# A change to a kernel

A Trainium2 kernel in raw Bass. Each change is traced through the code before it is run; then its result is given, and at the end why.

## The inputs

The reference program's inputs, by name, type and shape:

~~~text
L0_attn_a_x: float32 [2, 1024, 128]
L0_attn_a_W_qk: float32 [128, 2048]
L0_attn_a_W_out: float32 [1024, 128]
L0_attn_b_W_in: float32 [128, 512]
L0_attn_b_b_in: float32 [512]
L0_attn_b_conv_w: float32 [256, 3]
L0_attn_b_conv_b: float32 [256]
L0_attn_b_W_dt: float32 [256, 64]
L0_attn_b_b_dt: float32 [64]
L0_attn_b_W_B: float32 [256, 64]
L0_attn_b_b_B: float32 [64]
L0_attn_b_W_C: float32 [256, 64]
L0_attn_b_b_C: float32 [64]
L0_attn_b_W_si: float32 [64, 256]
L0_attn_b_b_si: float32 [256]
L0_attn_b_D: float32 [256]
L0_attn_b_W_out: float32 [256, 128]
L0_attn_b_b_out: float32 [128]
L0_ffn_gate_w: float32 [128, 16]
L0_ffn_gate_b: float32 [16]
L0_ffn_shared_wg: float32 [128, 64]
L0_ffn_shared_wu: float32 [128, 64]
L0_ffn_shared_wd: float32 [64, 128]
L0_ffn_experts_wg: float32 [16, 128, 64]
L0_ffn_experts_wu: float32 [16, 128, 64]
L0_ffn_experts_wd: float32 [16, 64, 128]
~~~

## The kernel

This version passes the check below. Parts that the changes do not touch are left out, as marked.

~~~python
from contextlib import ExitStack
import concourse.bass as bass
from concourse import mybir
FP32 = mybir.dt.float32
F32R = mybir.dt.float32r
BF16 = mybir.dt.bfloat16
I32 = mybir.dt.int32
ALU = mybir.AluOpType
ACT = mybir.ActivationFunctionType
AX = mybir.AxisListType
P = 128
BATCH, SEQ, D = 2, 1024, 128
TOKENS = BATCH * SEQ
TILES = TOKENS // P
BANK = 512
GROUPS = TOKENS // BANK
PER = BANK // P
EPS = 1e-5
HEADS, DH = 16, 64
PAIRS = HEADS // 2
QT = SEQ // P
BETA = DH ** -0.5
MASKED = -3.0e38
EXPERTS, INTER = 16, 64
STEPS = EXPERTS // 2 + 1
INNER, STATE, TAPS = 256, 64, 3
def wait(eng, sem, value):
    if not isinstance(value, int) or value > 0:
        eng.wait_ge(sem, value)
def bcast(ap, n):
    return ap.unsqueeze(2).to_broadcast([ap.shape[0], ap.shape[1], n])
class Scope:
    def __init__(self, nc, tag):
        self.nc, self.tag, self.stack = nc, tag, ExitStack()
    def __enter__(self):
        self.stack.__enter__()
        return self
    def __exit__(self, *a):
        return self.stack.__exit__(*a)
    def sb(self, name, shape, dt=FP32):
        return self.stack.enter_context(self.nc.sbuf_tensor(f"{self.tag}_{name}", shape, dt))
    def ps(self, name, n=1):
        banks = [self.stack.enter_context(self.nc.psum_tensor(f"{self.tag}_{name}{i}", [P, BANK], FP32))
                 for i in range(n)]
        return banks if n > 1 else banks[0]
    def sem(self, name):
        return self.stack.enter_context(self.nc.semaphore(f"{self.tag}_{name}"))
def row_statistics(dve, stats, moments, x, small, count, done):
    for t in range(x.shape[1]):
        last = dve.bn_stats(stats[:, t, :], x[:, t, :])
    last.then_inc(small, 1)
    dve.wait_ge(small, count + 1)
    for t in range(x.shape[1]):
        last = dve.bn_aggr(moments[:, t, :], stats[:, t, :])
    last.then_inc(done, 1)
    return count + 1
def scale_rows(dve, out, x, moments, rstd, done):
    for t in range(x.shape[1]):
        last = dve.tensor_scalar(out[:, t, :], x[:, t, :], moments[:, t, 0:1], rstd[:, t:t + 1], ALU.subtract, ALU.mult)
    last.then_inc(done, 1)
def layernorm_transposed(nc, s, k, load, banks, xn, sync_first, vector_first, gpsimd_work):
    EARLY = GROUPS // BATCH
# ... lines 63 to 69 left out
    inverted = s.sem("inverted")
    transposed, high, low = s.sem("transposed"), s.sem("high"), s.sem("low")
    def grp(t, n):
        return t[:, n * PER:(n + 1) * PER, :]
    def cols(t, n):
        return t[:, n * PER:(n + 1) * PER]
    def norm(eng, n):
        eng.wait_ge(inverted, n + 1)
        scale_rows(eng, grp(xn, n), grp(k.x, n), grp(moments, n), cols(rstd, n), normed)
    def turn(pe, n):
        pe.wait_ge(normed, n + 1)
        for j in range(PER):
            last = pe.transpose(tp[n % EARLY][:, j * P:(j + 1) * P], xn[:, n * PER + j, :], k.ident[:, :])
        last.then_inc(transposed, 1)
    def high_part(act, n):
        act.wait_ge(transposed, n + 1)
        act.activation(k.xhi[:, n * BANK:(n + 1) * BANK], tp[n % EARLY][:, :], ACT.Copy).then_inc(high, 1)
    def low_part(dve, n):
        dve.wait_ge(high, n + 1)
        c = slice(n * BANK, (n + 1) * BANK)
        dve.tensor_tensor(k.xlo[:, c], tp[n % EARLY][:, :], k.xhi[:, c].bitcast(FP32), ALU.subtract).then_inc(low, 1)
    with nc.Block() as block:
        @block.sync
        def _(sp):
            load(sp, x_loaded)
            sync_first(sp)
        @block.gpsimd
        def _(pool):
            gpsimd_work(pool)
# ... lines 99 to 101 left out
            def statistics(n):
                dve.wait_ge(x_loaded[n], 16)
                count[0] = row_statistics(dve, grp(stats, n), grp(moments, n), grp(k.x, n), small, count[0], varied)
            def invert(n):
                dve.wait_ge(rooted, n + 1)
                dve.reciprocal(cols(rstd, n), cols(sd, n)).then_inc(inverted, 1)
            for n in range(EARLY):
                statistics(n)
            for n in range(EARLY):
                invert(n)
                norm(dve, n)
            for n in range(EARLY, GROUPS):
                statistics(n)
            vector_first(dve)
            for n in range(EARLY):
                low_part(dve, n)
            for n in range(EARLY, GROUPS):
                invert(n)
        @block.scalar
        def _(act):
            act.wait_ge(k.ident_made, 2)
            for n in range(GROUPS):
                act.wait_ge(varied, n + 1)
                act.activation(cols(sd, n), grp(moments, n)[:, :, 1], ACT.Sqrt, bias=k.eps[:, :]).then_inc(rooted, 1)
            for n in range(EARLY):
                high_part(act, n)
        @block.tensor
        def _(pe):
            for n in range(EARLY):
                turn(pe, n)
    def later(piece):
        def issue(eng):
            for n in range(EARLY, GROUPS):
                piece(eng, n)
        return issue
    return later(norm), later(turn), later(high_part), later(low_part), low
HALF = QT // 2
UNITS = PAIRS * BATCH
SLOTS = [[(0, 0, 4)], [(1, 1, 4), (3, 3, 4)], [(2, 2, 4), (6, 6, 8)], [(0, 4, 8)], [(1, 4, 8)], [(2, 4, 8)],
         [(3, 4, 8)], [(4, 4, 8)], [(5, 5, 8), (7, 7, 8)]]
NSLOT = len(SLOTS)
MAX_FILLS = [[(0, 0, 1, 0), (1, 0, 2, P)], [(3, 0, 4, 0)], [(2, 0, 3, 0)], [(4, 0, 4, 0)], [(5, 0, 4, 0)],
             [(6, 4, 7, 0)], [(6, 0, 4, 0)], [(7, 0, 4, 0)], [(4, 4, 5, 0), (5, 4, 6, P)], [(7, 4, 8, 0)]]
NMAX = len(MAX_FILLS)
BURSTS = [[(0, 0), (1, 0), (2, 0), (1, 1)], [(3, 0), (2, 1)], [(4, 0)], [(5, 0), (6, 0)], [(7, 0), (8, 0), (8, 1)]]
NBURST = len(BURSTS)
ROUNDS = [[("S", 0)], [("S", 1), ("M", 0), ("S", 2), ("M", 1)], [("S", 3), ("M", 2), ("S", 4), ("M", 3), ("M", 4)],
          [("S", 5), ("M", 5), ("S", 6), ("M", 6), ("M", 7)], [("M", 8), ("S", 7), ("M", 9), ("S", 8)]]
FIRST_OF_HALF = {0: 0, 1: 1}
BURST_OF = [max(r for r, b in enumerate(BURSTS) if any(s == slot for s, _ in b)) for slot in range(NSLOT)]
SUM_NEEDS = [1, 0, 1, 2, 4, 2, 5, 6, 7, 8, 8]
NSUM = len(SUM_NEEDS)
HALF_SUMS = [4, NSUM]
SUMMED_AT = [1, 2, 5, 4, 4, 6, 7, 8, 10]
def ring_uses():
    uses = [("K", 0, 0), ("Q", 0, 0), ("T", 0, 0)] + [("M", 0, m) for m in range(NMAX)] + [("K", 1, 0)]
    for unit in range(UNITS):
        more = unit + 1 < UNITS
        for r, row in enumerate(ROUNDS):
            if r == 0 and more:
                uses.append(("T", unit + 1, 0))
            uses += [(what, unit if what == "S" else unit + 1, n) for what, n in row if what == "S" or more]
            if r == 0 and more:
                uses.append(("Q", unit + 1, 0))
            if r == NBURST - 1 and unit + 2 < UNITS:
                uses.append(("K", unit + 2, 0))
    return uses
def attention(nc, k, w_qk, load_x, load_w_out):
    uses = ring_uses()
    number = {use: i for i, use in enumerate(uses)}
    with Scope(nc, "at") as s:
        def two(name, dt=F32R):
            return [s.sb(f"{name}{u}", [P, SEQ], dt) for u in range(2)]
        qh, ql, kh, kl, m_rows = two("qh"), two("ql"), two("kh"), two("kl"), two("m_rows")
        probs = s.sb("probs", [P, 2, NSLOT * BANK])
        sums = k.x[:, :, :].rearrange("p t d -> p (t d)").rearrange("p (l q) -> p l q", l=2)
        k_nat = [s.sb(f"k_nat{u}", [P, QT, P]) for u in range(3)]
        k_t = k.room[:, 0:SEQ]
        w_raw = s.sb("w_raw", [P, 2, P])
        w_hi = [s.sb(f"w_hi{i}", [P, 2, P], F32R) for i in range(2)]
        w_lo = [s.sb(f"w_lo{i}", [P, 2, P], F32R) for i in range(2)]
        inv = [s.sb(f"inv{h}", [P, BANK]) for h in range(2)]
        half_max = s.sb("half_max", [P, 2, QT, 2])
        row_max = s.sb("row_max", [P, 2, DH])
        neg_pick = s.sb("neg_pick", [P, QT])
        ones_r = s.sb("ones_r", [P, P], F32R)
        ones = s.sb("ones", [P, DH])
        eye2, mask2 = s.sb("eye2", [P, 2, P], BF16), s.sb("mask2", [P, 2, P], BF16)
        after_query = s.sb("after_query", [P, BANK])
        ring = [s.stack.enter_context(nc.psum_tensor(f"at_ring{i}", [P, 2, BANK], FP32)) for i in range(3)]
        out_ps, misc = s.ps("out"), s.ps("misc")
        consts, cleared = s.sem("consts"), s.sem("cleared")
        w_loaded, w_split = s.sem("w_loaded"), s.sem("w_split")
# ... lines 195 to 202 left out
        def rows(l):
            return slice(DH * l, DH * l + DH)
        def pair(what, unit, n=0):
            return ring[number[(what, unit, n)] % 3]
        def pair_free(pe, what, unit, n=0):
            at = number[(what, unit, n)] - 3
            if at < 0:
                return
            before, u, m = uses[at]
            if before == "S":
                pe.wait_ge(exp_done, NSLOT * u + m + 1)
# ... lines 214 to 221 left out
        def at_slot(slot, seg=0):
            return slot * BANK + P * sum(b - a for _, a, b in SLOTS[slot][:seg])
        def part(slot, seg, a, b):
            at = at_slot(slot, seg) - P * SLOTS[slot][seg][1]
            return probs[:, :, at + a * P:at + b * P]
        def keys_low(eng, unit):
            eng.wait_ge(hi_done, 2 * unit + 1)
            eng.tensor_tensor(kl[unit % 2][:, :], k_t, kh[unit % 2][:, :].bitcast(FP32), ALU.subtract).then_inc(k_low, 1)
        def load_w(sp, p):
            wait(sp, w_split, 2 * p)
            sp.dma_start(w_raw[:, :, :], wq_view[:, :, p * P:(p + 1) * P]).then_inc(w_loaded, 16)
        def split_w(pool, p):
            pool.wait_ge(w_loaded, 16 * (p + 1))
            wait(pool, proj_ready, 4 * (p - 1))
            pool.tensor_copy(w_hi[p % 2][:, :, :], w_raw[:, :, :]).then_inc(w_split, 1)
            pool.wait_ge(w_split, 2 * p + 1)
            pool.tensor_tensor(w_lo[p % 2][:, :, :], w_raw[:, :, :], w_hi[p % 2][:, :, :].bitcast(FP32),
                               ALU.subtract).then_inc(w_split, 1)
# ... lines 240 to 256 left out
        def clear(dve):
            dve.memset(ones_r[:, :].bitcast(FP32), 1.0).then_inc(cleared, 1)
            dve.memset(ones[:, :], 1.0).then_inc(cleared, 1)
            dve.memset(row_max[:, :, :], 0.0).then_inc(cleared, 1)
            dve.memset(half_max[:, :, :, :], MASKED).then_inc(cleared, 1)
# ... lines 262 to 265 left out
        with nc.Block() as block:
            @block.sync
            def _(sp):
                for p in range(1, PAIRS):
                    load_w(sp, p)
                sp.wait_ge(knat_ps_ready, UNITS)
                sp.wait_ge(k_low, UNITS)
                load_w_out(sp)
            @block.gpsimd
            def _(pool):
                def add_up(unit, n):
# ... lines 277 to 282 left out
                    def add(a, b, left, right):
                        return pool.tensor_tensor(sums[:, :, a * P:b * P], left, right, ALU.add)
                    def more(a, b, slot, seg):
                        return add(a, b, sums[:, :, a * P:b * P], part(slot, seg, a, b))
# ... lines 287 to 304 left out
                    elif n == 9:
                        done = more(5, 8, 8, 0)
                    else:
                        done = more(7, 8, 8, 1)
                    done.then_inc(summed, 1)
# ... lines 310 to 317 left out
            def _(act):
                def keys_high(unit):
                    act.wait_ge(proj_ready, 2 * unit + 1)
                    if unit:
                        act.wait_ge(knat_ps_ready, unit)
                        act.wait_ge(k_low, unit)
                    bank = pair("K", unit)[:, :, :].rearrange("p h c -> p (h c)")
                    act.activation(k_t, bank, ACT.Copy).then_inc(kt_done, 1)
                    act.activation(kh[unit % 2][:, :], bank, ACT.Copy).then_inc(hi_done, 1)
                def queries_high(unit):
                    act.wait_ge(proj_ready, 2 * unit + 2)
                    bank = pair("Q", unit)[:, :, :].rearrange("p h c -> p (h c)")
                    act.activation(qh[unit % 2][:, :], bank, ACT.Copy).then_inc(hi_done, 1)
                def natural_keys(unit):
                    act.wait_ge(knat_ps_ready, unit + 1)
                    for l in range(2):
                        last = act.activation(k_nat[unit % 3][:, :, rows(l)],
                                              pair("T", unit)[:, l, :].rearrange("p (t c) -> p t c", t=QT), ACT.Copy)
                    last.then_inc(knat_done, 1)
                def invert(g, half):
                    n = 2 * g + half
                    act.wait_ge(den_ready, 2 * n + 2)
                    wait(act, out_used, n - 1)
                    act.activation(inv[half][:, :], misc[:, :], ACT.Ln).then_inc(ln_done, 1)
                    act.wait_ge(ln_done, n + 1)
                    act.activation(inv[half][:, :], inv[half][:, :], ACT.Exp, scale=-1.0).then_inc(inv_done, 1)
                def exponentials(unit, slot):
                    act.wait_ge(scores_ready, 2 * (NSLOT * unit + slot) + 2)
                    if unit:
                        act.wait_ge(av_done, 2 * (NBURST * (unit - 1) + BURST_OF[slot]) + 2)
                        act.wait_ge(summed, NSUM * (unit - 1) + SUMMED_AT[slot] + 1)
                    act.activation(probs[:, :, slot * BANK:(slot + 1) * BANK], pair("S", unit, slot)[:, :, :], ACT.Exp,
                                   scale=BETA).then_inc(exp_done, 1)
# ... lines 351 to 356 left out
                for unit in range(UNITS):
                    more = unit + 1 < UNITS
                    for r, row in enumerate(ROUNDS):
                        if r == 0 and more:
                            natural_keys(unit + 1)
# ... lines 362 to 374 left out
            def _(dve):
                def queries_low(unit):
                    dve.wait_ge(hi_done, 2 * unit + 2)
                    bank = pair("Q", unit)[:, :, :].rearrange("p h c -> p (h c)")
                    dve.tensor_tensor(ql[unit % 2][:, :], bank, qh[unit % 2][:, :].bitcast(FP32), ALU.subtract)\
                       .then_inc(q_low, 1)
                def maxima(unit, m):
                    dve.wait_ge(max_ready, 2 * (NMAX * unit + m) + 2)
                    for i, a, b, at in MAX_FILLS[m]:
                        w, out = (b - a) * P, int(a > 0)
                        if b <= i:
                            last = dve.reduce_max(half_max[:, :, i, out], pair("M", unit, m)[:, :, at:at + w], AX.X)
                            continue
                        for l in range(2):
                            sums_ps = pair("M", unit, m)[:, l, at:at + w]
                            last = dve.tensor_tensor_reduce(
                                out=sums_ps, in0=sums_ps, in1=after_query[:, BANK - w:BANK],
# ... lines 392 to 394 left out
                def join_maxima(unit):
                    dve.wait_ge(max_taken, NMAX * (unit + 1))
                    wait(dve, rows_ps_ready, 2 * unit)
                    dve.reduce_max(row_max[:, :, 0:QT], half_max[:, :, :, :], AX.X).then_inc(row_max_done, 1)
                def max_rows(unit):
                    dve.wait_ge(rows_ps_ready, 2 * unit + 2)
                    dve.tensor_tensor(m_rows[unit % 2][:, :].rearrange("r (i q) -> r i q", i=QT),
                                      misc[:, 0:P].unsqueeze(1).to_broadcast([P, QT, P]), bcast(neg_pick[:, :], P), ALU.mult)\
                       .then_inc(rows_done, 1)
                def scale_out(g, half):
                    dve.wait_ge(inv_done, 2 * g + half + 1)
                    dve.wait_ge(av_done, 2 * (NBURST * g + (NBURST if half else 1)))
                    at = (g // BATCH) * TOKENS + (g % BATCH) * SEQ + half * BANK
                    dve.tensor_tensor(k.attn_t[:, at:at + BANK], out_ps[:, :], inv[half][:, :], ALU.mult)\
                       .then_inc(out_used, 1)
                queries_low(0)
# ... lines 411 to 417 left out
                for unit in range(UNITS):
                    more = unit + 1 < UNITS
                    for r, row in enumerate(ROUNDS):
                        if r == 0:
                            if unit == 0:
# ... lines 423 to 442 left out
            def _(pe):
                def project(unit, what):
                    p, a = unit // 2, int(what == "K")
                    pe.wait_ge(w_split, 2 * p + 2)
                    pair_free(pe, what, unit)
                    for half in range(2):
                        at = (unit % BATCH) * SEQ + half * BANK
                        c, out = slice(at, at + BANK), pair(what, unit)[:, half, :]
                        pe.matmul(out, w_hi[p % 2][:, a, :], k.xhi[:, c], start=True, stop=False)
                        pe.matmul(out, w_hi[p % 2][:, a, :], k.xlo[:, c], start=False, stop=False)
                        last = pe.matmul(out, w_lo[p % 2][:, a, :], k.xhi[:, c], start=False, stop=True)
                    last.then_inc(proj_ready, 1)
                def turn_keys(unit):
                    pe.wait_ge(kt_done, unit + 1)
                    pair_free(pe, "T", unit)
                    for j in range(QT):
                        for l in range(2):
                            last = pe.transpose(pair("T", unit)[:, l, j * DH:(j + 1) * DH], k_t[rows(l), j * P:(j + 1) * P],
                                                k.ident[rows(l), rows(l)])
                    last.then_inc(knat_ps_ready, 1)
                def max_scores(unit, m):
                    u, out = unit % 2, pair("M", unit, m)
                    pe.wait_ge(hi_done, 2 * unit + 2)
                    pair_free(pe, "M", unit, m)
                    for i, a, b, at in MAX_FILLS[m]:
                        for l in range(2):
                            last = pe.matmul(out[:, l, at:at + (b - a) * P], qh[u][rows(l), i * P:(i + 1) * P],
                                             kh[u][rows(l), a * P:b * P], start=True, stop=True)
                            if (i, a, b, at) == MAX_FILLS[m][-1]:
                                last.then_inc(max_ready, 1)
                def turn_max(unit):
                    pe.wait_ge(row_max_done, unit + 1)
                    wait(pe, ln_done, 2 * unit - 1)
                    for l in range(2):
                        pe.matmul(misc[rows(l), 0:P], row_max[:, l, :], k.ident[:, :], start=True, stop=True)\
                          .then_inc(rows_ps_ready, 1)
                def scores(unit, slot):
# ... lines 480 to 485 left out
                    for seg, (j, a, b) in enumerate(SLOTS[slot]):
# ... lines 487 to 492 left out
                        for l in range(2):
                            pe.matmul(to[l], kl[u][rows(l), keys], qh[u][rows(l), q], start=False, stop=False)
                        for h in range(2 if a == j else 0):
                            for l in range(2):
                                pe.matmul(to[l][:, 0:P], mask2[rows(l), h, :], eye2[rows(l), h, :], start=False, stop=False)
# ... lines 498 to 501 left out
                def outputs(g, r):
# ... lines 503 to 508 left out
                    for slot, seg in BURSTS[r]:
                        j, a, b = SLOTS[slot][seg]
                        o = (a % HALF) * P
                        for l in range(2):
                            at = at_slot(slot, seg)
                            last = pe.matmul(out_ps[rows(l), o:o + (b - a) * P], k_nat[g % 3][:, j, rows(l)],
                                             probs[:, l, at:at + (b - a) * P], start=(j == 0),
                                             stop=((slot, seg) == BURSTS[r][-1] and r in (0, NBURST - 1)))
                            if (slot, seg) == BURSTS[r][-1]:
                                last.then_inc(av_done, 1)
                def denominators(g, half):
                    pe.wait_ge(summed, NSUM * g + HALF_SUMS[half])
                    if half:
                        pe.wait_ge(rows_done, min(g + 2, UNITS))
                    wait(pe, ln_done, 2 * g + half)
                    for l in range(2):
                        pe.matmul(misc[rows(l), :], ones[:, :], sums[:, l, half * BANK:(half + 1) * BANK],
                                  start=True, stop=True).then_inc(den_ready, 1)
                project(0, "K")
                project(0, "Q")
                turn_keys(0)
                pe.wait_ge(consts, 11)
                pe.wait_ge(cleared, 4)
                for m in range(NMAX):
                    if m == NMAX // 2:
                        turn_rest(pe)
                    max_scores(0, m)
                pe.wait_ge(x_low, GROUPS)
                project(1, "K")
                for unit in range(UNITS + 1):
                    more = unit + 1 < UNITS
                    for r, row in enumerate(ROUNDS):
                        if r == 0 and unit < UNITS:
                            turn_max(unit)
                        if unit:
                            outputs(unit - 1, r)
                        if r == 1 and unit:
                            denominators(unit - 1, 1)
                        if unit == UNITS:
                            continue
                        if r == 3:
                            denominators(unit, 0)
                        if r == 0 and more:
                            turn_keys(unit + 1)
                        for what, n in row:
                            if what == "S":
                                scores(unit, n)
                            elif more:
                                max_scores(unit + 1, n)
                        if r == 0 and more:
                            project(unit + 1, "Q")
                        if r == NBURST - 1 and unit + 2 < UNITS:
                            project(unit + 2, "K")
RING = 2
BUFS = 3
SPREAD = 4
LAST = STEPS - 1
NSTEPS = STEPS * GROUPS
PREPARE = dict(statistics=-21, root=-17, norm=-16, residual=-15, turn=-14, high=-13,
               low=-13, logits=-10, sigmoid=-9, natural=-8, route1=-8, route2=-7, route3=-6, turn_w=-5, w_high=-5)
FINISH = dict(add_up=0, statistics=2, root=4, norm=4, turn=6, high=7, low=7)
SOURCE_TILES = [[-23, -22.8, -22.6, -22.4], [-20, -19, -18, -17], [-13, -10, -9, -8.7], [-6.4, -6.3, -6.2, -2.5]]
SOURCE_ADDED = [-22, -12.5, -8.5, -1.3]
ORDER = ["source", "add_up", "sigmoid"] + [p for p in PREPARE if p != "sigmoid"]
def agenda(pieces, with_finish, tiles=False):
    found = []
    for n in range(GROUPS):
        for piece in pieces:
            if piece == "source":
                found += [(at, piece, n, t) for t, at in enumerate(SOURCE_TILES[n])] if tiles else \
                    [(SOURCE_ADDED[n], piece, n, 0)]
            if piece in PREPARE:
                at = PREPARE[piece] + STEPS * n
                if piece == "root" and n == 1:
                    at = PREPARE["sigmoid"]
                found.append((at, piece, n, "prepare"))
            if piece in FINISH and (with_finish or piece == "add_up"):
                found.append((FINISH[piece] + STEPS * (n + 1), piece, n, "finish"))
    return sorted(found, key=lambda f: (f[0], ORDER.index(f[1])))
class GroupNorm:
    def __init__(self, s, tag):
        self.xn = s.sb(f"{tag}_xn", [P, PER, D])
        self.stats, self.moments = s.sb(f"{tag}_stats", [P, PER, 6]), s.sb(f"{tag}_moments", [P, PER, 2])
        self.sd, self.rstd = [s.sb(f"{tag}_{n}", [P, PER]) for n in ("sd", "rstd")]
        self.small, self.varied, self.rooted, self.normed, self.turned, self.high, self.low = [
            s.sem(f"{tag}_{n}") for n in ("small", "varied", "rooted", "normed", "turned", "high", "low")]
    def statistics(self, dve, n, x):
        row_statistics(dve, self.stats, self.moments, x, self.small, 2 * n, self.varied)
    def norm(self, dve, n, x):
        dve.wait_ge(self.rooted, n + 1)
        dve.reciprocal(self.rstd[:, :], self.sd[:, :]).then_inc(self.small, 1)
        dve.wait_ge(self.small, 2 * n + 2)
        wait(dve, self.turned, n)
        scale_rows(dve, self.xn, x, self.moments, self.rstd, self.normed)
    def low_part(self, dve, n, lo, hi, bank):
        dve.wait_ge(self.high, n + 1)
        dve.tensor_tensor(lo, bank[:, :], hi.bitcast(FP32), ALU.subtract).then_inc(self.low, 1)
    def root(self, act, n, eps):
        act.wait_ge(self.varied, n + 1)
        act.activation(self.sd[:, :], self.moments[:, :, 1], ACT.Sqrt, bias=eps[:, :]).then_inc(self.rooted, 1)
    def high_part(self, act, n, hi, bank):
        act.wait_ge(self.turned, n + 1)
        act.activation(hi, bank[:, :], ACT.Copy).then_inc(self.high, 1)
    def turn(self, pe, n, bank, ident):
        pe.wait_ge(self.normed, n + 1)
        for t in range(PER):
            last = pe.transpose(bank[:, t * P:(t + 1) * P], self.xn[:, t, :], ident[:, :])
        last.then_inc(self.turned, 1)
def mixture(nc, tag, k, f, source, source_ready=None, load_x=None, weights=None, next_norm=False, store=None, ahead_of=None):
    with Scope(nc, tag) as s:
        g_ps, u_ps, acc, misc = s.ps("g", RING), s.ps("u", RING), s.ps("acc"), s.ps("misc", 2)
        src_ps = [g_ps[0], g_ps[1], u_ps[0], u_ps[1]]
        gate = [s.sb(f"gate{r}", [P, BANK]) for r in range(BUFS)]
        prod = [s.sb(f"prod{r}", [P, BANK]) for r in range(BUFS)]
        hid = [s.sb(f"hid{r}", [P, BANK]) for r in range(BUFS)]
        wb = [s.sb(f"wb{r}", [P, BANK]) for r in range(SPREAD)]
        wb_loaded = [s.sem(f"wb_loaded{r}") for r in range(SPREAD)]
        g_ready, u_ready = s.sem("g_ready"), s.sem("u_ready")
        gated, weighted = s.sem("gated"), s.sem("weighted")
        hid_ready, down_done, acc_used, stored = s.sem("hid_ready"), s.sem("down_done"), s.sem("acc_used"), s.sem("stored")
        x_loaded = [s.sem(f"x_loaded{n}") for n in range(GROUPS if load_x else 0)]
        sourced, added, summed = s.sem("sourced"), s.sem("added"), s.sem("summed")
        before, after = GroupNorm(s, "before"), GroupNorm(s, "after") if next_norm else None
        score_t = s.sb("score_t", [EXPERTS, BANK])
        full = [P, PER, EXPERTS]
# ... lines 634 to 641 left out
        wt_far = nc.dram_tensor(f"{tag}_wt_far", [2, EXPERTS, BANK], FP32)
# ... lines 643 to 648 left out
        def grp(t, n):
            return t[:, n * PER:(n + 1) * PER, :]
        def cols(n):
            return slice(n * BANK, (n + 1) * BANK)
        def interleave(pieces, emit, step, tiles=False):
            todo = agenda(pieces, next_norm, tiles)
            for g in range(-1, NSTEPS):
                if g >= 0:
                    step(g)
                while todo and todo[0][0] <= g:
                    emit(*todo.pop(0)[1:])
                if g == -1:
                    step(None)
            step(NSTEPS)
            for item in todo:
                emit(*item[1:])
        with nc.Block() as block:
            @block.tensor
            def _(pe):
                def up(out, hi, lo, st, n):
                    wh = hi[:, 2 * st:2 * st + 2, :].rearrange("p e i -> p (e i)")
                    wl = lo[:, 2 * st:2 * st + 2, :].rearrange("p e i -> p (e i)")
                    pe.matmul(out[:, :], wh, k.xhi[:, cols(n)], start=True, stop=False)
                    pe.matmul(out[:, :], wh, k.xlo[:, cols(n)], start=False, stop=False)
                    return pe.matmul(out[:, :], wl, k.xhi[:, cols(n)], start=False, stop=True)
                def down(g):
                    n, st = divmod(g, STEPS)
                    pe.wait_ge(hid_ready, g + 1)
                    if st == 0:
                        wait(pe, acc_used, n)
                    for t in range(PER):
                        last = pe.matmul(acc[:, t * P:(t + 1) * P], hid[g % BUFS][:, t * P:(t + 1) * P],
                                         f.wd[:, st, :], start=(st == 0 and t == 0), stop=(st == LAST),
                                         skip_group_check=True)
                    last.then_inc(down_done, 1)
                def step(g):
# ... lines 685 to 689 left out
                    if g == NSTEPS:
                        down(g - 2)
                        return down(g - 1)
                    n, st = divmod(g, STEPS)
                    r = g % RING
                    if st == 0:
                        pe.wait_ge(before.low, n + 1)
                    if g == 1:
                        pe.wait_ge(added, GROUPS)
# ... lines 699 to 702 left out
                    if g == 0:
                        emit("turn_w", 0, "first")
                        emit("logits", 1, "first")
                    if g > 1:
                        down(g - 2)
                def emit(piece, n, kind):
# ... lines 709 to 717 left out
                    elif piece == "turn":
                        if n == 0:
                            pe.wait_ge(before.low, GROUPS)
                        else:
                            pe.wait_ge(nat_read, GROUPS)
                            pe.wait_ge(after.low, n)
                        after.turn(pe, n, misc[0], k.ident)
                    elif piece == "logits" and (n != 1 or kind == "first"):
                        if n == 0 and weights:
                            pe.wait_ge(low_split, 1)
                        pe.wait_ge(before.low, n + 1)
                        wait(pe, wt_done, n)
                        o = misc[1][0:EXPERTS, :]
                        pe.matmul(o, f.gate_hi[:, :], k.xhi[:, cols(n)], start=True, stop=False)
                        pe.matmul(o, f.gate_hi[:, :], k.xlo[:, cols(n)], start=False, stop=False)
                        pe.matmul(o, f.gate_lo[:, :], k.xhi[:, cols(n)], start=False, stop=True)\
                          .then_inc(logit_ready, 1)
                    elif piece == "natural":
                        pe.wait_ge(scored, n + 1)
                        if next_norm:
                            wait(pe, after.low, n - 2)
                        for t in range(PER):
                            last = pe.transpose(misc[0][:, t * EXPERTS:(t + 1) * EXPERTS],
                                                score_t[:, t * P:(t + 1) * P], k.ident[0:EXPERTS, 0:EXPERTS])
                        last.then_inc(nat_ready, 1)
                    elif piece == "turn_w" and (n > 0 or kind == "first"):
                        pe.wait_ge(w_ready, n + 1)
                        for t in range(PER):
                            last = pe.transpose(misc[1][0:EXPERTS, t * P:(t + 1) * P], w[:, t, :], k.ident[:, :])
                        last.then_inc(wt_ready, 1)
                interleave(("source", "turn", "logits", "natural", "turn_w"), emit, step, tiles=True)
            @block.scalar
            def _(act):
                def step(g):
                    if g is None or g == NSTEPS:
                        return
                    act.wait_ge(g_ready, g + 1)
                    wait(act, hid_ready, g - BUFS + 1)
                    act.activation(gate[g % BUFS][:, :], g_ps[g % RING][:, :], ACT.Silu).then_inc(gated, 1)
                def emit(piece, n, kind):
                    norm = before if kind == "prepare" else after
                    if piece == "root":
                        norm.root(act, n, k.eps)
# ... lines 761 to 764 left out
                    elif piece == "high":
# ... lines 766 to 772 left out
                        if n == 1 and norm is before:
                            act.preload_act_table_set("silu_and_others")
                    elif piece == "sigmoid":
                        act.wait_ge(logit_ready, n + 1)
                        wait(act, nat_ready, n)
                        act.activation(score_t[:, :], misc[1][0:EXPERTS, :], ACT.Sigmoid, bias=f.gate_b[:, :])\
                           .then_inc(scored, 1)
                    elif piece == "w_high":
                        act.wait_ge(wt_ready, n + 1)
                        wait(act, wt_stored, 16 * n)
                        act.activation(f.wt[:, :], misc[1][0:EXPERTS, :], ACT.Copy).then_inc(wt_done, 1)
                interleave(("root", "high", "sigmoid", "w_high"), emit, step)
            @block.vector
            def _(dve):
                count = [0]
                def then(ins):
                    count[0] += 1
                    ins.then_inc(route_step, 1)
                    dve.wait_ge(route_step, count[0])
                def step(g):
                    if g is None or g == NSTEPS:
                        return
                    n, st = divmod(g, STEPS)
                    r = g % BUFS
                    if st < LAST:
                        dve.wait_ge(weighted, LAST * n + st + 1)
                    else:
                        dve.wait_ge(gated, g + 1)
                    dve.wait_ge(u_ready, g + 1)
                    wait(dve, down_done, g - BUFS + 1)
                    left = prod[r] if st < LAST else gate[r]
                    dve.tensor_tensor(hid[r][:, :], left[:, :], u_ps[g % RING][:, :], ALU.mult).then_inc(hid_ready, 1)
                def emit(piece, n, kind):
                    norm = before if kind == "prepare" else after
                    if piece == "source":
                        dve.wait_ge(sourced, n + 1)
# ... lines 809 to 813 left out
                    elif piece == "statistics":
                        if norm is before:
                            dve.wait_ge(added, n + 1)
                        else:
                            dve.wait_ge(acc_used, n + 1)
                        norm.statistics(dve, n, grp(k.x, n))
                    elif piece == "norm":
# ... lines 821 to 823 left out
                        if ahead_of and n == 1 and norm is after:
                            ahead_of.split_low(dve)
                    elif piece == "low":
                        norm.low_part(dve, n, k.xlo[:, cols(n)], k.xhi[:, cols(n)], misc[0])
                        if weights and n == 0 and norm is before:
                            for i, (lo, hi, src) in enumerate(((f.gate_lo[:, :], f.gate_hi[:, :], gate_raw[:, :]),
# ... lines 830 to 832 left out
                                dve.tensor_tensor(lo, src, hi.bitcast(FP32), ALU.subtract).then_inc(low_split, 1)
                    elif piece == "route1":
                        if weights and n == 0:
                            dve.wait_ge(iota_made, 1)
# ... lines 837 to 847 left out
                        then(last)
                    elif piece == "route2":
                        dve.tensor_copy(at_f[:, :, :], at_top[:, :, 0:2].rearrange("p t r -> p r t"))
                        then(dve.reciprocal(rec[:, :], den[:, :]))
                        dve.tensor_tensor(share[:, :, :], top[:, :, 0:2].rearrange("p t r -> p r t"),
                                          rec[:, :].unsqueeze(1).to_broadcast([P, 2, PER]), ALU.mult)
                        then(dve.tensor_tensor(picked[:, :, :, :], f.iota[:, :, :].unsqueeze(1).to_broadcast([P, 2, PER, EXPERTS]),
                                               at_f[:, :, :].unsqueeze(3).to_broadcast([P, 2, PER, EXPERTS]), ALU.is_equal))
                    elif piece == "route3":
                        then(dve.tensor_tensor(parts[:, :, :, :], picked[:, :, :, :],
                                               share[:, :, :].unsqueeze(3).to_broadcast([P, 2, PER, EXPERTS]), ALU.mult))
                        wait(dve, wt_ready, n)
                        dve.tensor_tensor(w[:, :, :], parts[:, 0, :, :], parts[:, 1, :, :], ALU.add).then_inc(w_ready, 1)
                    elif piece == "add_up":
                        dve.wait_ge(down_done, STEPS * (n + 1))
                        dve.wait_ge(summed, n + 1)
                        dve.tensor_tensor(grp(k.x, n), grp(k.xr, n),
                                          acc[:, :].rearrange("p (t d) -> p t d", t=PER), ALU.add).then_inc(acc_used, 1)
                interleave(("source", "statistics", "norm", "low", "route1", "route2", "route3", "add_up"),
                           emit, step)
            @block.gpsimd
            def _(pool):
# ... lines 870 to 877 left out
                def step(g):
                    if g is None or g == NSTEPS:
                        return
                    n, st = divmod(g, STEPS)
                    if st < LAST:
                        pool.wait_ge(gated, g + 1)
                        q = LAST * n + st
                        pool.wait_ge(wb_loaded[q % SPREAD], 32 * (q // SPREAD + 1))
                        wait(pool, hid_ready, g - BUFS + 1)
                        pool.tensor_tensor(prod[g % BUFS][:, :], gate[g % BUFS][:, :], wb[q % SPREAD][:, :], ALU.mult)\
                            .then_inc(weighted, 1)
                def emit(piece, n, kind):
                    wait(pool, summed, n)
                    pool.wait_ge(before.normed, n + 1)
                    pool.tensor_tensor(grp(k.xr, n), grp(k.x, n), before.xn[:, :, :], ALU.add).then_inc(summed, 1)
                interleave(("residual",), emit, step)
            if True:
                @block.sync
                def _(sp):
                    def spread(n, st):
                        q = LAST * n + st
                        wait(sp, weighted, q - SPREAD + 1)
                        for e in range(2):
                            sp.dma_start(wb[q % SPREAD][e * INTER:(e + 1) * INTER, :],
                                         wt_far[n % 2, 2 * st + e, :].partition_broadcast(INTER))\
                              .then_inc(wb_loaded[q % SPREAD], 16)
# ... lines 904 to 918 left out
                    for n in range(GROUPS + 1):
# ... lines 920 to 925 left out
                        if n and store is not None:
                            sp.wait_ge(acc_used, n)
                            sp.dma_start(grp(store, n - 1), grp(k.x, n - 1)).then_inc(stored, 16)
                        for st in range(SPREAD, LAST if n < GROUPS else 0):
                            spread(n, st)
                    if store is not None:
                        sp.wait_ge(stored, 16 * GROUPS)
class StateSpaceWeights:
    def __init__(self, s, ins):
        KT = INNER // P
# ... lines 936 to 947 left out
        def dma(dst, src):
            slow = src.ap[-1][0] != 1
            sp.dma_start(dst, src, allow_slow_non_contiguous=slow).then_inc(self.loaded, 16)
            self.count += 16
        def col(v):
            return v.rearrange("(c p) -> p c", p=P)
# ... lines 954 to 969 left out
    def split_high(self, act):
        act.wait_ge(self.w_in_loaded, 16)
        act.activation(self.w_in_hi[:, :], self.w_in[:, :], ACT.Copy).then_inc(self.split, 1)
    def split_low(self, dve):
        dve.wait_ge(self.split, 1)
        dve.tensor_tensor(self.w_in_lo[:, :], self.w_in[:, :], self.w_in_hi[:, :].bitcast(FP32), ALU.subtract)
def state_space(nc, k, v, z):
    KT = INNER // P
    PAD = TAPS - 1
    SETS = BATCH * KT
    MAIN = 2 * SETS
    GATE_BANKS = 5
    with Scope(nc, "ss") as s:
# ... lines 983 to 986 left out
        def room(n):
            used[0] += n
            return k.attn_t[:, used[0] - n:used[0]]
# ... lines 990 to 1007 left out
        def fill(i):
            gate, i = divmod(i, MAIN)
            h, i = divmod(i, SETS)
            b, c = divmod(i, KT)
            return gate * KT + c, b, h
        def bank(i):
            return i if i < MAIN else 8 - GATE_BANKS + (i - MAIN) % GATE_BANKS
        def tokens(b, h):
            return slice(b * SEQ + h * BANK, b * SEQ + (h + 1) * BANK)
        def on_gpsimd(h, i):
            return h == 0 or i % 2 == 0
        def half(h):
            return slice(h * BANK, (h + 1) * BANK)
        with nc.Block() as block:
# ... lines 1022 to 1046 left out
            def _(pe):
                def project_in(i):
                    m, b, h = fill(i)
                    if i >= MAIN:
                        pe.wait_ge(in_used, bank(i) + 1 if i < MAIN + GATE_BANKS else i - GATE_BANKS + 1)
                    o, c, r = ps[bank(i)][:, :], slice(m * P, (m + 1) * P), tokens(b, h)
                    pe.matmul(o, v.w_in_hi[:, c], k.xhi[:, r], start=True, stop=False)
                    pe.matmul(o, v.w_in_hi[:, c], k.xlo[:, r], start=False, stop=False)
                    pe.matmul(o, v.w_in_lo[:, c], k.xhi[:, r], start=False, stop=True).then_inc(in_ready, 1)
                def states(h):
                    for q, name in enumerate(("dt", "B", "C")):
                        for b in range(BATCH):
                            if q == 0:
                                pe.wait_ge(conv_used, SETS * h + KT * (b + 1))
                            for c in range(KT):
                                last = pe.matmul(ps[3 * h + q][b * STATE:(b + 1) * STATE, :], w_s[name][:, c, :],
                                                 xs[c][:, tokens(b, h)], start=(c == 0), stop=(c == KT - 1))
                        last.then_inc(ssm_ready, 1)
                def turn_y(h):
                    pe.wait_ge(y_done, h + 1)
                    for t in range(PER):
                        at = (h * PER + t) * P
                        last = pe.transpose(ps[6 + h][:, t * P:(t + 1) * P], y[:, at:at + P], k.ident[:, :])
                    last.then_inc(nat_ready, 1)
                def turn_back(h):
                    pe.wait_ge(normed, h + 1)
                    for t in range(PER):
                        last = pe.transpose(ps[6 + h][:, t * P:(t + 1) * P],
                                            y_c[:, h, 2 * t:2 * t + 2, :].rearrange("p b s -> p (b s)"), k.ident[:, :])
                    last.then_inc(yt_ready, 1)
                def project(h, sets):
                    if sets[0] == 0:
                        pe.wait_ge(yt_done, h + 1)
                    for i in sets:
                        b, c = divmod(i, KT)
                        if i >= 3:
                            pe.wait_ge(si_used, SETS * h + i - 2)
                        r = slice(b * STATE, (b + 1) * STATE)
                        pe.matmul(ps[3 * h + i % 3][:, :], w_si[r, c * P:(c + 1) * P], yt[r, half(h)],
                                  start=True, stop=True).then_inc(si_ready, 1)
# ... lines 1087 to 1101 left out
            def _(act):
                def use(i):
                    m, b, h = fill(i)
                    act.wait_ge(in_ready, i + 1)
                    dst = xm[m][:, b, PAD + h * BANK:PAD + (h + 1) * BANK] if m < KT else sg[m - KT][:, tokens(b, h)]
                    act.activation(dst, ps[bank(i)][:, :], ACT.Identity if m < KT else ACT.Sigmoid,
                                   bias=b_in[:, m:m + 1]).then_inc(in_used, 1)
                def silu(h):
                    for i in range(SETS):
                        b, c = divmod(i, KT)
                        act.wait_ge(conv_done, SETS * h + i + 1)
                        act.activation(xs[c][:, tokens(b, h)], cv[h][:, i, :], ACT.Silu, bias=conv_b[:, c:c + 1])\
                           .then_inc(conv_used, 1)
                def gates(h):
                    act.wait_ge(ssm_ready, 3 * h + 1)
                    act.activation(dt_t[:, half(h)], ps[3 * h][:, :], ACT.Sigmoid, bias=b_s["dt"][:, :])\
                       .then_inc(dt_done, 1)
                def root(h):
                    act.wait_ge(varied, h + 1)
                    act.activation(sd[:, h, :], moments[:, h, :, 1], ACT.Sqrt, bias=k.eps[:, :]).then_inc(rooted, 1)
                def copy(h):
                    act.wait_ge(yt_ready, h + 1)
                    act.activation(yt[:, half(h)], ps[6 + h][:, :], ACT.Copy).then_inc(yt_done, 1)
# ... lines 1125 to 1139 left out
            def _(dve):
                count = [0]
                def then(ins):
                    count[0] += 1
                    ins.then_inc(link, 1)
                    dve.wait_ge(link, count[0])
                def convolve(h):
                    for i in range(SETS):
                        b, c = divmod(i, KT)
                        dve.wait_ge(in_used, SETS * h + i + 1)
                        if h:
                            dve.wait_ge(tapped, i + 1)
                        o, at = cv[h][:, i, :], h * BANK
                        if h == 0:
                            then(dve.tensor_scalar(o, xm[c][:, b, at:at + BANK], conv_w[:, c, 0:1], None, ALU.mult))
                        then(dve.scalar_tensor_tensor(out=o, in0=xm[c][:, b, at + 1:at + 1 + BANK],
                                                      scalar=conv_w[:, c, 1:2], in1=o, op0=ALU.mult, op1=ALU.add))
                        dve.scalar_tensor_tensor(out=o, in0=xm[c][:, b, at + 2:at + 2 + BANK],
                                                 scalar=conv_w[:, c, 2:3], in1=o, op0=ALU.mult, op1=ALU.add)\
                           .then_inc(conv_done, 1)
                def scan(h):
                    r = half(h)
                    dve.wait_ge(dt_done, h + 1)
                    dve.tensor_scalar(decay[:, r], dt_t[:, r], -1.0, 1.0, ALU.mult, ALU.add)
                    dve.wait_ge(ssm_ready, 3 * h + 2)
                    then(dve.scalar_tensor_tensor(out=drive[:, r], in0=ps[3 * h + 1][:, :], scalar=b_s["B"][:, :],
                                                  in1=dt_t[:, r], op0=ALU.add, op1=ALU.mult))
                    first = 0.0 if h == 0 else state[:, BANK - 1:BANK]
                    then(dve.tensor_tensor_scan(state[:, r], decay[:, r], drive[:, r], first, ALU.mult, ALU.add))
                    dve.wait_ge(ssm_ready, 3 * h + 3)
                    dve.scalar_tensor_tensor(out=y[:, r], in0=ps[3 * h + 2][:, :], scalar=b_s["C"][:, :],
                                             in1=state[:, r], op0=ALU.add, op1=ALU.mult).then_inc(y_done, 1)
                def natural(h):
                    return ps[6 + h][:, :].rearrange("p (t s) -> p t s", s=STATE)
                def statistics(h):
                    dve.wait_ge(nat_ready, h + 1)
                    count[0] = row_statistics(dve, stats[:, h, :, :], moments[:, h, :, :], natural(h), link, count[0], varied)
                def norm(h):
                    dve.wait_ge(rooted, h + 1)
                    then(dve.reciprocal(rstd[:, h, :], sd[:, h, :]))
                    scale_rows(dve, y_c[:, h, :, :], natural(h), moments[:, h, :, :], rstd[:, h, :], normed)
                def close(h, i):
                    b, c = divmod(i, KT)
                    r = tokens(b, h)
                    dve.wait_ge(si_ready, SETS * h + i + 1)
                    dve.wait_ge(skipped, SETS * h + i + 1)
                    dve.tensor_tensor(z[c][:, r], z[c][:, r], ps[3 * h + i % 3][:, :], ALU.add).then_inc(si_used, 1)
                    if not on_gpsimd(h, i):
                        dve.wait_ge(si_used, SETS * h + i + 1)
                        dve.tensor_tensor(z[c][:, r], z[c][:, r], sg[c][:, r], ALU.mult)
# ... lines 1190 to 1210 left out
    def pick(prefix):
        return {n[len(prefix):]: a for n, a in ins.items() if n.startswith(prefix)}
# ... lines 1213 to 1222 left out
            def _(pool):
                pool.memset(k.eps[:, :], EPS).then_inc(ident_made, 1)
                pool.memset(k.ident[:, :], 0.0).then_inc(ident_made, 1)
                pool.wait_ge(ident_made, 2)
                pool.affine_select(out=k.ident[:, :], in_=k.ident[:, :], compare_op=ALU.not_equal, fill=1.0,
                                   base=0, pattern=[[-1, P]], channel_multiplier=1)
        def load_x(sp, sems):
            for n in range(GROUPS):
                sp.dma_start(k.x[:, n * PER:(n + 1) * PER, :], x_view[:, n * PER:(n + 1) * PER, :])\
                  .then_inc(sems[n], 16)
# ... lines 1233 to 1236 left out
            def load_w_out(sp):
                sp.dma_start(k.room[:, :].rearrange("r (p n) -> r p n", p=PAIRS),
                             ins["attn_a_W_out"].rearrange("(p r) n -> r p n", r=P)).then_inc(w_out_loaded, 16)
# ... lines 1240 to 1242 left out
def rest(nc, k, r, ins, pick, load_x, w_out_loaded, out_view):
    KT = INNER // P
# ... lines 1245 to 1257 left out
        def attention_out(pe, tile, out):
            for p in range(PAIRS):
                last = pe.matmul(out, k.attn_t[:, p * TOKENS + tile * P:p * TOKENS + (tile + 1) * P], w_out[:, p, :],
                                 start=(p == 0), stop=(p == PAIRS - 1))
            return last
# ... lines 1263 to 1267 left out
        def ssm_out(pe, tile, out):
            for c in range(KT):
                last = pe.matmul(out, z[c][:, tile * P:(tile + 1) * P], ssm.w_out[:, c, :],
                                 start=(c == 0), stop=(c == KT - 1))
            return last
        mixture(nc, "m2", k, f, ssm_out, store=out_view)
def kernel(**inputs):
# ... lines 1275 to 1279 left out
    for name, a in inputs.items():
        a = np.ascontiguousarray(a)
        arrays[f"in_{name}"] = a
        ins[name[len("L0_"):]] = nc.dram_tensor(f"in_{name}", a.shape, mybir.dt.from_np(a.dtype),
                                                kind="ExternalInput").ap()
    out = nc.dram_tensor("out", (BATCH, SEQ, D), FP32, kind="ExternalOutput").ap()
# ... lines 1286 to 1289 left out
~~~

## The check

Each version is built for the chip and then run in the instruction-level simulator with its race detector on. The run must end, and the outputs must be finite and agree with the reference within bounds. A version can fail by a data race, a semaphore race, a deadlock, NaN or inf, wrong values, a read of memory that it has not written, or a refusal by the build. The simulator fills memory that was never written with NaN and refuses most reads of bytes that still belong to an earlier tile. The race detector takes semaphore waits and drains, with what follows from them, as order. Queue order serves between TensorE's matmuls and transposes, except in the row-tile case below; on another engine it does not order a compute instruction's write after an earlier compute instruction's read, whatever the distance. It also counts as data races, when nothing orders them, two engines on one PSUM bank and 32-partition quadrant, reads included; two matmuls from different row tiles of one tiling mode into one bank and quadrant; and two Pool instructions in which different Q7 cores both read or both write the same 16 partitions, the cores being counted from each operand's start partition. A wait on an engine's compute instruction covers its earlier compute instructions. Most reads of SBUF or PSUM bytes last written under another tensor's name are refused, padding included.

## Change 1, to the kernel above

~~~diff
--- before.py
+++ after.py
@@ -145,8 +145,8 @@
 NMAX = len(MAX_FILLS)
 BURSTS = [[(0, 0), (1, 0), (2, 0), (1, 1)], [(3, 0), (2, 1)], [(4, 0)], [(5, 0), (6, 0)], [(7, 0), (8, 0), (8, 1)]]
 NBURST = len(BURSTS)
-ROUNDS = [[("S", 0)], [("S", 1), ("M", 0), ("S", 2), ("M", 1)], [("S", 3), ("M", 2), ("S", 4), ("M", 3), ("M", 4)],
-          [("S", 5), ("M", 5), ("S", 6), ("M", 6), ("M", 7)], [("M", 8), ("S", 7), ("M", 9), ("S", 8)]]
+ROUNDS = [[("S", 0)], [("S", 1), ("M", 0), ("S", 2), ("M", 1)], [("M", 2), ("S", 3), ("S", 4), ("M", 3), ("M", 4)],
+          [("M", 5), ("S", 5), ("S", 6), ("M", 6), ("M", 7)], [("S", 7), ("M", 8), ("S", 8), ("M", 9)]]
 FIRST_OF_HALF = {0: 0, 1: 1}
 BURST_OF = [max(r for r, b in enumerate(BURSTS) if any(s == slot for s, _ in b)) for slot in range(NSLOT)]
 SUM_NEEDS = [1, 0, 1, 2, 4, 2, 5, 6, 7, 8, 8]
@@ -565,7 +565,8 @@
 LAST = STEPS - 1
 NSTEPS = STEPS * GROUPS
 PREPARE = dict(statistics=-21, root=-17, norm=-16, residual=-15, turn=-14, high=-13,
-               low=-13, logits=-10, sigmoid=-9, natural=-8, route1=-8, route2=-7, route3=-6, turn_w=-5, w_high=-5)
+               low=-13, logits=-10, sigmoid=-9, natural=-8, route1=-8, route2=-7, route3=-6, turn_w=-3, w_high=-3)
+SOONER = dict.fromkeys(PREPARE, 2) | dict(natural=1, route1=1)
 FINISH = dict(add_up=0, statistics=2, root=4, norm=4, turn=6, high=7, low=7)
 SOURCE_TILES = [[-23, -22.8, -22.6, -22.4], [-20, -19, -18, -17], [-13, -10, -9, -8.7], [-6.4, -6.3, -6.2, -2.5]]
 SOURCE_ADDED = [-22, -12.5, -8.5, -1.3]
@@ -578,7 +579,7 @@
                 found += [(at, piece, n, t) for t, at in enumerate(SOURCE_TILES[n])] if tiles else \
                     [(SOURCE_ADDED[n], piece, n, 0)]
             if piece in PREPARE:
-                at = PREPARE[piece] + STEPS * n
+                at = PREPARE[piece] + STEPS * n - (SOONER[piece] if n > 1 else 0)
                 if piece == "root" and n == 1:
                     at = PREPARE["sigmoid"]
                 found.append((at, piece, n, "prepare"))
~~~

### Trace

1. Diff by hunk.
 - `ROUNDS`: rounds 2 and 3 now start with M2 and M5, and round 4 becomes S7, M8, S8, M9. This touches the `ring` order (3 pairs of PSUM banks), `pair_free`, `exp_done` and `max_taken`.
 - `PREPARE`: `turn_w` and `w_high` go from -5 to -3. `SOONER` is a new dict: 2 for every piece, 1 for `natural` and `route1`.
 - `agenda`: subtracts `SOONER[piece]` when `n > 1`. This touches `misc[0]`, `misc[1]`, `f.wt`, `score_t`, and the semaphores `logit_ready`, `scored`, `wt_ready`, `wt_done`.

2. Ring order. Does the reorder break the numbering? `ring_uses()` builds `uses` from `ROUNDS`, and the PE loop `for what, n in row` walks the same rows. A unit now runs T, S0, Q, S1, M0, S2, M1, M2, S3, S4, M3, M4, M5, S5, S6, M6, M7, S7, M8, S8, M9, K. The S numbers and the M numbers each still rise, so the counts `NSLOT * u + m + 1` and `2 * (NMAX * unit + m) + 2` keep their meaning. At the last unit `more` is false in both places, so M drops out of both.

3. Ring waits. K now follows M9, and the use three back is M8 instead of S7. `pair_free` picks its wait from `uses[at]`. Its M and K branches are left out, as are the consumer loops over `row`; the printed part is generic in `before`. The exponentials wait on `av_done` and `summed` of the previous unit, whose `outputs(unit - 1, r)` are still issued at the start of each round. No printed line fails here.

4. Times of the moved pieces, with `STEPS` = 9.
 - `turn_w` and `w_high`: n=0 at -3, n=1 at 6 (formerly 4), n=2 at -3+18-2 = 13, n=3 at 22. The last two are unchanged.
 - `logits`: n=0 at -10, n=1 at -1 (skipped there, because the piece needs `kind == "first"`), n=2 at -10+18-2 = 6 (formerly 8), n=3 at 15 (formerly 17).
 - `sigmoid`: n=1 at 0, n=2 at 7, n=3 at 16.
 - `natural`: 1, 9, 18 for n=1, 2, 3.

5. `logits` of group 2 and `turn_w` of group 1 now share time 6. Which one does PE issue first? The sort key is `(f[0], ORDER.index(f[1]))`. `ORDER` is source, add_up, sigmoid, then the `PREPARE` keys in order: statistics, root, norm, residual, turn, high, low, logits, natural, route1, route2, route3, turn_w, w_high. So `logits` 2 stands before `turn_w` 1, and both are emitted after `step(6)`.

6. What does `logits` 2 wait for? The line is `wait(pe, wt_done, n)`, so `wt_done` must reach 2. The increment is in `w_high`: `act.activation(f.wt[:, :], misc[1][0:EXPERTS, :], ACT.Copy).then_inc(wt_done, 1)`, one per group. The value 2 therefore needs `w_high` of group 1, which starts with `act.wait_ge(wt_ready, n + 1)`, i.e. `wt_ready` of 2. That second increment comes from the last transpose of `turn_w` 1, which PE holds behind `logits` 2 in its own stream.

7. Could `turn_w` 1 be issued elsewhere? `step(0)` emits `emit("turn_w", 0, "first")` and `emit("logits", 1, "first")`, so only group 0 is early. The first `logits` 1 needs `wt_done` of 1, supplied by `w_high` 0 from that `turn_w` 0. Group 1 has only its agenda entry. The cycle is PE `logits` 2 → ACT `w_high` 1 → PE `turn_w` 1. The Trainium skill's architecture page says each engine has its own instruction stream and synchronizes through semaphores, and a blocked wait at the head holds what follows it. In the old order `turn_w` 1 at 4 preceded `logits` 2 at 8.

8. Remaining places. `logits` 3 at 15 needs `wt_done` of 3, and `turn_w` 2 is at 13: satisfied. `natural` 2 at 9 waits for `scored` of 3 from `sigmoid` 2 at 7: in order. `statistics` 2 at -5 follows `norm` 1 at -7 and SOURCE_ADDED -8.5, and `row_statistics` waits for `small` before `bn_aggr`, which covers the reads of `norm` 1, so `moments` is not overwritten early. `route1` and `route2` of group 2 both fall at 9 and `ORDER` keeps route1 first. The prepare branch of `turn` and parts of `norm` and `route1` are left out; nothing is claimed about them.

9. Weighing: the ring reorder shows no fault in printed lines. The tie at 6 is resolved the same way on every schedule, in every `mixture` call, and needs no unlucky timing. The forecast is that PE and ACT wait on each other for ever near step 6 of the first mixture.

Verdict before the run: it deadlocks (chance of passing: 3 in 100).

### Result

The version deadlocked.

~~~text
DeadlockException: Deadlock detected!
simulate(): machine quiescent with 42 timeline(s) still parked — deadlock:
  core 0 I-6942: parked on SemWait { wait: SyncWait { sync_type: semaphore, id: 181, ant_name: Some("m1_wt_done"), wait_mode: sem_ge_imm, wait_value: Some(2), wait_reg: None }, receive_overhead_ns: 29 }
  core 0 I-6961: parked on DeviceAcqui
~~~

## Trying a fix

Steps 5 to 7 hold. I-6942 is parked on `m1_wt_done` at value 2, the wait of `logits` 2; `turn_w` 1, at -3+9 = 6, ties and sorts behind it. The line for I-6961 is cut. A repair must place `turn_w` 1 before time 6.

~~~diff
--- before.py
+++ after.py
@@ -566,5 +566,5 @@
 NSTEPS = STEPS * GROUPS
 PREPARE = dict(statistics=-21, root=-17, norm=-16, residual=-15, turn=-14, high=-13,
-               low=-13, logits=-10, sigmoid=-9, natural=-8, route1=-8, route2=-7, route3=-6, turn_w=-3, w_high=-3)
+               low=-13, logits=-10, sigmoid=-9, natural=-8, route1=-8, route2=-7, route3=-6, turn_w=-4, w_high=-4)
 SOONER = dict.fromkeys(PREPARE, 2) | dict(natural=1, route1=1)
 FINISH = dict(add_up=0, statistics=2, root=4, norm=4, turn=6, high=7, low=7)
~~~

With -4, `turn_w` and `w_high` fall at 5, 12 and 21 for groups 1 to 3, ahead of `logits` 2 at 6 and `logits` 3 at 15, and after `route3` at 3, 10 and 19. On ACT, `w_high` 1 also precedes `sigmoid` 2 at 7. `SOONER` and `ROUNDS` stay. The remaining risk is a fault hidden by the deadlock in the earlier preparation of groups 2 and 3, where some waits are left out. Chance of passing: 86 in 100.

The patched version passed the check.

The run confirms that `turn_w` 1 at 5, ahead of `logits` 2 at 6, ends the deadlock; the patched version was not run on a chip. This cures the fault. "A repair must place `turn_w` 1 before time 6" is false: `logits=1` in `SOONER` would put `logits` 2 at 7. The message names neither the engine nor the piece of I-6942. The sync engine's lines that store `f.wt` are left out and may wait for the same count, so the message alone does not show that I-6942 is the wait of `logits` 2; either wait would be parked by the cycle. Half of the shift from -5 to -3 is given up; in groups 2 and 3 the pieces now fall at 12 and 21, one earlier than the 13 and 22 of the kernel before the change. No run tested the `ROUNDS` hunk alone.

## Why change 1 failed

The deciding rule is the code's sort key, with the Trainium skill's architecture page, which gives each engine one instruction stream. Before the change the times were 4 for `turn_w` 1 and 8 for `logits` 2, so the transposes came first on PE. A chip would be harmed too: a semaphore wait that nothing can satisfy hangs it, as the skill's page on debugging hangs says of unsatisfiable waits (not run).

The trace in hindsight. Steps 5 to 7 decided it, and they hold. Recounted, the times in step 4 on which they rest hold as well. Steps 3 and 8 leave doubts because parts of `pair_free`, `turn`, `norm` and `route1` are not printed. The patched version keeps the `ROUNDS` reorder and `SOONER`, so its pass settles them for the check only, and only together.

To carry over. When pieces of an agenda are shifted in time, recompute the times of every pair on one engine where one piece waits for a semaphore that the other leads to, and resolve ties by the sort's second key.
